# A change to a kernel

A Trainium2 kernel in raw Bass. Each change is traced through the code before it is run; then its result is given, and at the end why.

## The inputs

From the reference program:

~~~python
kernel_name = 'mk_dlrm_tower_d1_rec_r8_1a3c7e'
~~~

The reference program's inputs, by name, type and shape:

~~~text
dense_ctx: float32 [1024, 16]
ids: int32 [1024, 32]
tbl_0: float32 [12500, 64]
tbl_1: float32 [1000, 64]
tbl_2: float32 [1250, 64]
tbl_3: float32 [12500, 64]
tbl_4: float32 [1250, 64]
tbl_5: float32 [1250, 64]
tbl_6: float32 [125000, 64]
tbl_7: float32 [1250, 64]
tbl_8: float32 [1250, 64]
tbl_9: float32 [1250, 64]
tbl_10: float32 [1250, 64]
tbl_11: float32 [1250, 64]
tbl_12: float32 [1250, 64]
tbl_13: float32 [125000, 64]
tbl_14: float32 [12500, 64]
tbl_15: float32 [1250, 64]
tbl_16: float32 [125000, 64]
tbl_17: float32 [1250, 64]
tbl_18: float32 [1250, 64]
tbl_19: float32 [1000, 64]
tbl_20: float32 [12500, 64]
tbl_21: float32 [12500, 64]
tbl_22: float32 [12500, 64]
tbl_23: float32 [1000, 64]
tbl_24: float32 [1250, 64]
tbl_25: float32 [1250, 64]
tbl_26: float32 [12500, 64]
tbl_27: float32 [1000, 64]
tbl_28: float32 [1000, 64]
tbl_29: float32 [1000, 64]
tbl_30: float32 [1250, 64]
tbl_31: float32 [1250, 64]
W_top1: float32 [512, 512]
b_top1: float32 [512]
W_top2: float32 [512, 256]
b_top2: float32 [256]
W_top3: float32 [256, 1]
L0_rec_kernel: float32 [64, 496, 64]
~~~

## The kernel

This version passes the check below.

~~~python
import concourse.bass as bass
from concourse import mybir
from contextlib import ExitStack
BATCH, FIELDS, EMBED, DENSE = 1024, 32, 64, 16
H1, H2 = 512, 256
P = 128
PAIRS = FIELDS * (FIELDS - 1) // 2
TILES = BATCH // P
QUARTERS = TILES // 2
QB = 2 * P
PACKS = FIELDS // 2
GROUP = 4
GROUPS = PACKS // GROUP
GW = 2 * GROUP * EMBED
W = 4 * P
RING = 12
XRING = 2 * PACKS
TRING = 3
ARING = 6
F_UNITS = [(k, j) for k in range(GROUP, PACKS) for j in range(k // GROUP)]
B_UNITS = [(g, part) for g in range(GROUPS) for part in range(2)]
NF, NBU = len(F_UNITS), len(B_UNITS)
BURST = 6
FRING = 2 * BURST
ROUNDS = NF // BURST
LAST = TILES * ROUNDS
CELLS = (
    ([(6, f) for f in range(6)] + [(0, 1)],
     [(7, f) for f in range(7)]),
    ([(2, 0), (2, 1), (2, 3)] + [(4, f) for f in range(4)],
     [(3, 0), (3, 1), (5, 4)] + [(5, f) for f in range(4)]),
)
NCELLS = 7
CW = NCELLS * EMBED
GROUP_SUMS = 2 * 2 * NCELLS
def passes(part, n):
    out = []
    for cell, (field, _) in enumerate(CELLS[part][n]):
        if out and out[-1][0] == field:
            out[-1][2] += 1
        else:
            out.append([field, cell, 1])
    return out
COL, GROUP_COLS, PACK_COLS, _at = {}, [], {}, 0
for _k in range(PACKS):
    if _k % GROUP == 0:
        _begin = _at
        for _part in range(2):
            COL[_k // GROUP, _part] = slice(_at, _at + CW)
            _at += CW
        GROUP_COLS.append(slice(_begin, _at))
    _begin = _at
    for _m in range(_k // GROUP * GROUP):
        COL["F", _k, _m] = slice(_at, _at + P)
        _at += P
    PACK_COLS[_k] = slice(_begin, _at)
KCOLS = _at
def z_slot(u, n):
    at = 2 * u + n
    return at % 3, at // 3
def units_of(t):
    feature = [("F", t, u) for u in range(NF)]
    batch = [("B", t, u) for u in range(NBU)]
    if t < 2:
        out = []
        for x in feature:
            k, j = F_UNITS[x[2]]
            if k % GROUP == 0 and j == 0:
                out += batch[2 * (k // GROUP - 1):2 * (k // GROUP)]
            out.append(x)
        return out + batch[-2:]
    if t < TILES - 1:
        every = NF // NBU
        return [x for n in range(NBU) for x in batch[n:n + 1] + feature[every * n:every * (n + 1)]]
    return [x for n in range(NBU) for x in batch[n:n + 1] + feature[n:n + 1]] + feature[NBU:]
UNITS = [x for t in range(TILES) for x in units_of(t)]
COUNT = {unit: n + 1 for n, unit in enumerate(UNITS)}
TILE_DONE = [max(COUNT["F", t, NF - 1], COUNT["B", t, NBU - 1]) for t in range(TILES)]
ROUND_DONE = [COUNT["F", r // ROUNDS, (r % ROUNDS + 1) * BURST - 1] for r in range(LAST)]
def first_use(p):
    t, k = divmod(p, PACKS)
    g = k // GROUP
    uses = [COUNT["F", t, F_UNITS.index((k, 0))]] if g else []
    return min(uses + [COUNT["B", t, 2 * g]]) - 1
def fills_of(t):
    base, begin = t * PACKS, t * (NF + NBU)
    groups = [tuple(range(base + g, base + g + GROUP)) for g in range(0, PACKS, GROUP)]
    if t == 0:
        return [(groups[0], 0)] + [((p,), first_use(p) - 1) for p in range(base + GROUP, base + PACKS)]
    if t == 1:
        pairs = [(p, p + 1) for p in range(base + GROUP, base + PACKS, 2)]
        return [(groups[0], begin - 2)] + [(pair, first_use(pair[0]) - 2) for pair in pairs]
    if t == 2:
        pairs = [(p, p + 1) for p in range(base + GROUP, base + PACKS, 2)]
        return [(groups[0], begin - 4)] + [(pair, begin + n) for pair, n in zip(pairs, (-1, 1, 5, 9, 15, 22))]
    if t == 3:
        return [(packs, begin + n) for packs, n in zip(groups, (-12, -4, 2, 12))]
    return [(packs, begin + (g - 2) * 8 - 4) for g, packs in enumerate(groups)]
FILLS = [(at, packs) for t in range(TILES) for packs, at in fills_of(t)]
FILL_OF = {p: j for j, (_, packs) in enumerate(FILLS) for p in packs}
TURN_LAG, PIECE_LAG, PIECE_STEP = 16, 24, 8
PIECES = 4
PIECE_BANKS = (2, 2, 2, 1)
PER_QUARTER = sum(PIECE_BANKS)
def schedule():
    at = []
    for n, unit in enumerate(UNITS):
        at.append((n, 2, unit))
    for j, (n, packs) in enumerate(FILLS):
        at.append((n, 1, ("fill", j)))
    for r in range(LAST - 1):
        at.append((min(ROUND_DONE[r] + (3 if r < 2 * ROUNDS else 8), len(UNITS)), 0.5 if r < 2 * ROUNDS else 0.8, ("sums", r)))
    for q in range(QUARTERS):
        done = 2 * (q + 1) * (NF + NBU)
        at.append((min(done + TURN_LAG, len(UNITS)), 0.3, ("turn", q)))
        if q < QUARTERS - 1:
            at += [(done + PIECE_LAG + PIECE_STEP * piece, 0.2, ("piece", q, piece)) for piece in range(PIECES)]
    return [x for _, _, x in sorted(at, key=lambda x: x[:2])]
SCHEDULE = schedule()
def piece_count(q, piece):
    return q * PER_QUARTER + sum(PIECE_BANKS[:piece + 1])
PREP_COUNT = {use: n + 1 for n, use in enumerate(x for x in SCHEDULE if x[0] in ("fill", "turn"))}
TURNS = [x for x in SCHEDULE if x[0] in ("F", "B", "piece")] + [("piece", QUARTERS - 1, piece) for piece in range(PIECES)]
TURN_OF = {who: a for a, who in enumerate(TURNS)}
def scalar_schedule():
    out, halves, units = [], [], 0
    for x in SCHEDULE:
        if x[0] in ("F", "B"):
            units += 1
            if halves and (units % 2 == 0 or x[1] == TILES - 1 and units % 4 == 1):
                out.append(halves.pop(0))
            if x[0] == "B":
                halves += [("half", x[1], x[2], n) for n in range(2)]
        else:
            if x[0] == "turn":
                out += halves
                halves = []
            out.append(x)
    return out
SCALAR_SCHEDULE = scalar_schedule()
def build(nc, ids, tables, kmat, dense, w1, b1, w2, b2, w3, sel, ident, y):
    fp32, i32 = mybir.dt.float32, mybir.dt.int32
    ALU, ACT = mybir.AluOpType, mybir.ActivationFunctionType
    ctx = ExitStack()
    with ctx:
        def sb(name, shape, dt=fp32):
            return ctx.enter_context(nc.sbuf_tensor(name, shape, dt))
        def sem(name):
            return ctx.enter_context(nc.semaphore(name))
        ids_sb = sb("ids_sb", [P, BATCH // P, FIELDS], i32)
        ident_sb = sb("ident_sb", [P, P])
        sel_sb = sb("sel_sb", [P, 62])
        w1_sb = sb("w1_sb", [P, 4, H1])
        w2_sb = sb("w2_sb", [P, H1 // P, H2])
        w3_sb = sb("w3_sb", [P, H2 // P])
        b1_sb = sb("b1_sb", [P, H1 // P])
        b2_sb = sb("b2_sb", [P, H2 // P])
        k_sb = sb("k_sb", [P, KCOLS])
        raw = sb("raw", [P, RING, GW])
        xt = sb("xt", [P, XRING, P])
        prod = sb("prod", [P, FRING, 2, W])
        prod_a = sb("prod_a", [P, ARING, 2, CW])
        zb = sb("zb", [P, TILES, P])
        zt = sb("zt", [P, 3, QB])
        zbt = sb("zbt", [P, QB])
        h1 = sb("h1", [P, H1 // P, QB])
        h2 = sb("h2", [P, H2 // P, QB])
        y_sb = sb("y_sb", [1, 2, QB])
        t_ps = ctx.enter_context(nc.psum_tensor("t_ps", [P, TRING, 2, W], fp32))
        prep_ps = ctx.enter_context(nc.psum_tensor("prep_ps", [P, W], fp32))
        z_ps = ctx.enter_context(nc.psum_tensor("z_ps", [P, W], fp32))
        ids_in, ident_in, sel_in, weights_in = sem("ids_in"), sem("ident_in"), sem("sel_in"), sem("weights_in")
        dense_in = sem("dense_in")
        group_in = [sem(f"group_in{g}") for g in range(GROUPS)]
        k_in = {k: sem(f"k_in{k}") for k in range(GROUP, PACKS)}
        gathered = [sem(f"gathered{s}") for s in range(RING * GROUP)]
        prep_done, prep_copied = sem("prep_done"), sem("prep_copied")
        t_done, prod_done, summed, z_copied = sem("t_done"), sem("prod_done"), sem("summed"), sem("z_copied")
        reduced = sem("reduced")
        layer_done, layer_copied = sem("layer_done"), sem("layer_copied")
        y_stored = [sem(f"y_stored{n}") for n in range(2)]
        block = ctx.enter_context(nc.Block())
        def slot_of(t, k):
            return (t * PACKS + k) % XRING
        def pack_copied(t, k):
            return PREP_COUNT["fill", FILL_OF[t * PACKS + k]]
        def nth(t, u):
            return t * NBU + u
        @block.sync
        def _(sp):
            sp.dma_start(ids_sb[:], ids).then_inc(ids_in, 16)
            sp.dma_start(sel_sb[:], sel).then_inc(sel_in, 16)
            for k in range(PACKS):
                if k == GROUP + 6:
                    sp.wait_ge(prep_done, PREP_COUNT["fill", FILL_OF[0]])
                if k >= 3 * GROUP:
                    sp.wait_ge(prep_done, PREP_COUNT["fill", FILL_OF[k - 2 * GROUP]])
                if k % GROUP == 0:
                    cols = GROUP_COLS[k // GROUP]
                    sp.dma_start(k_sb[:, cols], kmat[:, cols]).then_inc(group_in[k // GROUP], 16)
                if k >= GROUP:
                    cols = PACK_COLS[k]
                    sp.dma_start(k_sb[:, cols], kmat[:, cols]).then_inc(k_in[k], 16)
        @block.gpsimd
        def _(pool):
            pool.wait_ge(ids_in, 16)
            for p in range(TILES * PACKS):
                t, k = divmod(p, PACKS)
                n, at = divmod(p, GROUP)
                if n >= RING and at == 0:
                    pool.wait_ge(prod_done, COUNT["B", (n - RING) // GROUPS, 2 * ((n - RING) % GROUPS) + 1])
                for f in range(2):
                    begin = (2 * at + f) * EMBED
                    nc.gpsimd.indirect_dma_start(
                        raw[:, n % RING, begin:begin + EMBED], None, tables[2 * k + f],
                        bass.IndirectOffsetOnAxis(ap=ids_sb[:, t, 2 * k + f:2 * k + f + 1], axis=0),
                    ).then_inc(gathered[n % RING * GROUP + at], 16)
        @block.scalar
        def _(act):
            act.dma_start(ident_sb[:], ident).then_inc(ident_in, 16)
            act.dma_start(zb[:, :, GROUPS * GROUP_SUMS:P], dense).then_inc(dense_in, 16)
            def load_weights():
                for dst, src in ((w1_sb, w1), (w2_sb, w2), (w3_sb, w3), (b1_sb, b1), (b2_sb, b2)):
                    act.dma_start(dst[:], src).then_inc(weights_in, 16)
            def copy_fill(j):
                act.wait_ge(prep_done, PREP_COUNT["fill", j])
                packs = FILLS[j][1]
                t, n = packs[0] // PACKS, len(packs)
                if t >= 2:
                    act.wait_ge(prod_done, TILE_DONE[t - 2])
                s = packs[0] % XRING
                nc.scalar.activation(xt[:, s:s + n, :], prep_ps[:, 0:n * P], ACT.Copy).then_inc(prep_copied, 1)
            def copy_turned(q):
                act.wait_ge(prep_done, PREP_COUNT["turn", q])
                if q:
                    act.wait_ge(layer_done, piece_count(q - 1, 1))
                nc.scalar.activation(zbt[:], prep_ps[:, 0:QB], ACT.Copy).then_inc(prep_copied, 1)
            def copy_z(t):
                q, half = divmod(t, 2)
                act.wait_ge(summed, (t + 1) * ROUNDS)
                if q:
                    act.wait_ge(layer_done, piece_count(q - 1, 1))
                nc.scalar.activation(zt[:, :, half * P:(half + 1) * P], z_ps[:, 0:3 * P], ACT.Copy).then_inc(z_copied, 1)
            def sum_half(t, u, n):
                g, part = B_UNITS[u]
                own = nth(t, u) % ARING
                act.wait_ge(prod_done, COUNT["B", t, u])
                begin = g * GROUP_SUMS + (2 * part + n) * NCELLS
                for f in range(NCELLS):
                    cells = prod_a[:, own, n, f * EMBED:(f + 1) * EMBED]
                    last = nc.scalar.activation(cells, cells, ACT.Copy, accum_out=zb[:, t, begin + f:begin + f + 1])
                if n:
                    last.then_inc(reduced, 1)
            def copy_layer(q, piece):
                slot = TURN_OF["piece", q, piece] % TRING
                if q == 0 and piece == 0:
                    act.wait_ge(weights_in, 80)
                for n in range(PIECE_BANKS[piece]):
                    act.wait_ge(layer_done, piece_count(q, piece) - PIECE_BANKS[piece] + n + 1)
                    if piece < 2:
                        m = 2 * piece + n
                        nc.scalar.activation(h1[:, m, :], t_ps[:, slot, n, 0:QB], ACT.Relu,
                                             bias=b1_sb[:, m:m + 1]).then_inc(layer_copied, 1)
                    elif piece == 2:
                        nc.scalar.activation(h2[:, n, :], t_ps[:, slot, n, 0:QB], ACT.Relu,
                                             bias=b2_sb[:, n:n + 1]).then_inc(layer_copied, 1)
                    else:
                        if q >= 2:
                            act.wait_ge(y_stored[q % 2], 16 * (q // 2))
                        nc.scalar.activation(y_sb[:, q % 2, :], t_ps[0:1, slot, 0, 0:QB],
                                             ACT.Copy).then_inc(layer_copied, 1)
                if piece == PIECES - 1:
                    act.wait_ge(layer_copied, piece_count(q, piece))
                    act.dma_start(y[:, q * QB:(q + 1) * QB], y_sb[:, q % 2, :]).then_inc(y_stored[q % 2], 16)
            for x in SCALAR_SCHEDULE:
                if x[0] == "fill":
                    copy_fill(x[1])
                elif x[0] == "half":
                    sum_half(*x[1:])
                elif x[0] == "turn":
                    copy_turned(x[1])
                elif x[0] == "piece":
                    copy_layer(*x[1:])
                elif x[0] == "sums" and x[1] % ROUNDS == ROUNDS - 1:
                    copy_z(x[1] // ROUNDS)
                    if x[1] == ROUNDS - 1:
                        load_weights()
            copy_z(TILES - 1)
            for piece in range(PIECES):
                copy_layer(QUARTERS - 1, piece)
            for n in range(2):
                act.wait_ge(y_stored[n], 16 * QUARTERS // 2)
        @block.vector
        def _(dve):
            def feature_multiply(t, u):
                r = t * ROUNDS + u // BURST
                slot, own, here = TURN_OF["F", t, u] % TRING, (t * NF + u) % FRING, slot_of(t, F_UNITS[u][0])
                if r >= 2 and u % BURST == 0:
                    dve.wait_ge(summed, r - 1)
                dve.wait_ge(t_done, COUNT["F", t, u])
                nc.vector.tensor_tensor(prod[:, own].rearrange("p n (m b) -> p (n m) b", b=P),
                                        t_ps[:, slot].rearrange("p n (m b) -> p (n m) b", b=P),
                                        xt[:, here:here + 1, :].broadcast_to([P, 2 * GROUP, P]),
                                        ALU.mult).then_inc(prod_done, 1)
            def batch_multiply(t, u):
                g, part = B_UNITS[u]
                out = prod_a[:, nth(t, u) % ARING]
                product = t_ps[:, TURN_OF["B", t, u] % TRING]
                rows = raw[:, (t * GROUPS + g) % RING, :]
                if nth(t, u) >= ARING:
                    dve.wait_ge(reduced, nth(t, u) - ARING + 1)
                dve.wait_ge(t_done, COUNT["B", t, u])
                def cells_times(cell, cells, fields):
                    cols = slice(cell * EMBED, (cell + cells) * EMBED)
                    return nc.vector.tensor_tensor(
                        out[:, :, cols], product[:, :, cols],
                        rows[:, fields * EMBED:(fields + cells) * EMBED].unsqueeze(1).broadcast_to([P, 2, cells * EMBED]),
                        ALU.mult)
                if part == 0:
                    cells_times(0, 6, 0)
                    cell, other = slice(6 * EMBED, CW), rows[:, EMBED:7 * EMBED].rearrange(
                        "p (c w) -> p c w", w=EMBED)[:, 0:6:5, :]
                else:
                    cells_times(0, 2, 0)
                    cells_times(3, 4, 0)
                    cell, other = slice(2 * EMBED, 3 * EMBED), rows[:, 3 * EMBED:5 * EMBED].rearrange(
                        "p (c w) -> p c w", w=EMBED)
                nc.vector.tensor_tensor(out[:, :, cell], product[:, :, cell], other, ALU.mult).then_inc(prod_done, 1)
            for kind, t, u in UNITS:
                if kind == "F":
                    feature_multiply(t, u)
                else:
                    batch_multiply(t, u)
        @block.tensor
        def _(pe):
            def take_turn(a):
                if a >= TRING:
                    who = TURNS[a - TRING]
                    if who[0] == "piece":
                        pe.wait_ge(layer_copied, piece_count(*who[1:]))
                    else:
                        pe.wait_ge(prod_done, COUNT[who])
                return a % TRING
            def feature_transform(t, u):
                k, j = F_UNITS[u]
                slot = take_turn(TURN_OF["F", t, u])
                pe.wait_ge(prep_copied, pack_copied(t, k))
                if t == 0:
                    pe.wait_ge(k_in[k], 16)
                for i in range(GROUP):
                    cols, x = COL["F", k, GROUP * j + i], slot_of(t, GROUP * j + i)
                    for n in range(2):
                        rows = slice(n * EMBED, (n + 1) * EMBED)
                        last = nc.tensor.matmul(t_ps[:, slot, n, i * P:(i + 1) * P], k_sb[rows, cols], xt[rows, x, :],
                                                start=True, stop=True)
                last.then_inc(t_done, 1)
            def batch_transform(t, u):
                g, part = B_UNITS[u]
                product = t_ps[:, take_turn(TURN_OF["B", t, u])]
                pe.wait_ge(prep_copied, pack_copied(t, GROUP * g + GROUP - 1))
                if t == 0:
                    pe.wait_ge(group_in[g], 16)
                for x in range(2):
                    for n in range(2):
                        todo, rows = passes(part, n), slice(n * EMBED, (n + 1) * EMBED)
                        if x < len(todo):
                            field, cell, cells = todo[x]
                            begin = COL[g, part].start + cell * EMBED
                            last = nc.tensor.matmul(product[:, n, cell * EMBED:(cell + cells) * EMBED],
                                                    xt[rows, slot_of(t, GROUP * g + field // 2), :],
                                                    k_sb[rows, begin:begin + cells * EMBED], start=True, stop=True)
                last.then_inc(t_done, 1)
            def transpose_fill(j):
                if PREP_COUNT["fill", j] > 1:
                    pe.wait_ge(prep_copied, PREP_COUNT["fill", j] - 1)
                for n, p in enumerate(FILLS[j][1]):
                    group, at = divmod(p, GROUP)
                    pe.wait_ge(gathered[group % RING * GROUP + at], 32 * (group // RING + 1))
                    last = nc.tensor.transpose(prep_ps[:, n * P:(n + 1) * P],
                                               raw[:, group % RING, at * P:(at + 1) * P], ident_sb[:])
                last.then_inc(prep_done, 1)
            def turn_sums(q):
                pe.wait_ge(prep_copied, PREP_COUNT["turn", q] - 1)
                pe.wait_ge(reduced, 2 * (q + 1) * NBU)
                if q == 0:
                    pe.wait_ge(dense_in, 16)
                for half in range(2):
                    last = nc.tensor.transpose(prep_ps[:, half * P:(half + 1) * P], zb[:, 2 * q + half, :], ident_sb[:])
                last.then_inc(prep_done, 1)
            def feature_sums(r):
                t, at = divmod(r, ROUNDS)
                pe.wait_ge(prod_done, ROUND_DONE[r])
                if r == 0:
                    pe.wait_ge(sel_in, 16)
                if at == 0 and t:
                    pe.wait_ge(z_copied, t)
                three = [(u, n) for u in range(at * BURST, (at + 1) * BURST) for n in range(2)]
                for x in range(0, len(three), 3):
                    for u, n in three[x:x + 3]:
                        group, pos = z_slot(u, n)
                        weights, src = sel_sb[:, 30 - 2 * pos:62 - 2 * pos], prod[:, (t * NF + u) % FRING, n, :]
                        nc.tensor.matmul(z_ps[32 * group:32 * group + 32, 0:3 * P], weights, src[:, 0:3 * P],
                                         start=(pos == 0), stop=(pos == 15))
                        last = nc.tensor.matmul(z_ps[3 * 32:P, group * P:(group + 1) * P], weights, src[:, 3 * P:W],
                                                start=(pos == 0 and group == 0), stop=(pos == 15 and group == 2))
                last.then_inc(summed, 1)
            def z_part(q, m, part, half=None):
                slot, n = TURN_OF["piece", q, m // 2] % TRING, m % 2
                cols = slice(0, QB) if half is None else slice(half * P, (half + 1) * P)
                z = zt[:, part, cols] if part < 3 else zbt[:, cols]
                return nc.tensor.matmul(t_ps[:, slot, n, cols], w1_sb[:, part, m * P:(m + 1) * P], z,
                                        start=(part == 3), stop=(part == 2 and half != 0))
            def last_layers(q):
                pe.wait_ge(prep_copied, PREP_COUNT["turn", q])
                pe.wait_ge(z_copied, TILES - 1)
                for piece in range(2):
                    take_turn(TURN_OF["piece", q, piece])
                    for m in (2 * piece, 2 * piece + 1):
                        z_part(q, m, 3)
                        for part in range(3):
                            z_part(q, m, part, 0)
                feature_sums(LAST - 1)
                pe.wait_ge(z_copied, TILES)
                for m in range(H1 // P):
                    for part in range(3):
                        last = z_part(q, m, part, 1)
                    last.then_inc(layer_done, 1)
                for piece in range(2, PIECES):
                    layer(q, piece)
            def layer(q, piece):
                slot = take_turn(TURN_OF["piece", q, piece])
                if piece == 0:
                    pe.wait_ge(z_copied, 2 * q + 2)
                    pe.wait_ge(prep_copied, PREP_COUNT["turn", q])
                    if q == 0:
                        pe.wait_ge(weights_in, 80)
                if piece < 2:
                    for m in (2 * piece, 2 * piece + 1):
                        for part in (3, 0, 1, 2):
                            last = z_part(q, m, part)
                        last.then_inc(layer_done, 1)
                elif piece == 2:
                    for n in range(2):
                        for t in range(H1 // P):
                            if n == 0:
                                pe.wait_ge(layer_copied, q * PER_QUARTER + t + 1)
                            last = nc.tensor.matmul(t_ps[:, slot, n, 0:QB], w2_sb[:, t, n * P:(n + 1) * P], h1[:, t, :],
                                                    start=(t == 0), stop=(t == H1 // P - 1))
                        last.then_inc(layer_done, 1)
                else:
                    for t in range(H2 // P):
                        pe.wait_ge(layer_copied, q * PER_QUARTER + H1 // P + t + 1)
                        last = nc.tensor.matmul(t_ps[0:1, slot, 0, 0:QB], w3_sb[:, t:t + 1], h2[:, t, :],
                                                start=(t == 0), stop=(t == H2 // P - 1))
                    last.then_inc(layer_done, 1)
            pe.wait_ge(ident_in, 16)
            for x in SCHEDULE:
                if x[0] == "fill":
                    transpose_fill(x[1])
                elif x[0] == "F":
                    feature_transform(*x[1:])
                elif x[0] == "B":
                    batch_transform(*x[1:])
                elif x[0] == "sums":
                    feature_sums(x[1])
                elif x[0] == "turn":
                    turn_sums(x[1])
                else:
                    layer(*x[1:])
            last_layers(QUARTERS - 1)
def kernel(dense_ctx, ids, W_top1, b_top1, W_top2, b_top2, W_top3, L0_rec_kernel, **tables):
    import numpy as np
    import concourse.bacc as bacc
    from concourse.bass_utils import run_bass_kernel_spmd
    def pair(i, j):
        return i * (2 * FIELDS - 1 - i) // 2 + (j - i - 1)
    k_epf = np.ascontiguousarray(np.asarray(L0_rec_kernel).transpose(2, 1, 0))
    w1 = np.asarray(W_top1)
    kmat = np.zeros((P, KCOLS), k_epf.dtype)
    w1_rows = np.zeros((4, P, H1), w1.dtype)
    sel = np.zeros((P, 62), np.float32)
    sel[:EMBED, 30] = 1
    sel[EMBED:, 31] = 1
    for u, (k, j) in enumerate(F_UNITS):
        for n in range(2):
            group, pos = z_slot(u, n)
            for i in range(GROUP):
                begin = COL["F", k, GROUP * j + i].start
                tile, row = (i, 32 * group + 2 * pos) if i < 3 else (group, 3 * 32 + 2 * pos)
                for c in range(2):
                    p = pair(2 * (GROUP * j + i) + n, 2 * k + c)
                    kmat[n * EMBED:(n + 1) * EMBED, begin + c * EMBED:begin + (c + 1) * EMBED] = k_epf[:, p]
                    w1_rows[tile, row + c] = w1[p]
    for g, part in B_UNITS:
        for n in range(2):
            rows, base = slice(n * EMBED, (n + 1) * EMBED), 2 * GROUP * g
            for cell, (field, other) in enumerate(CELLS[part][n]):
                p = pair(base + min(field, other), base + max(field, other))
                begin = COL[g, part].start + cell * EMBED
                kmat[rows, begin:begin + EMBED] = k_epf[:, p] if field < other else k_epf[:, p].T
                w1_rows[3, g * GROUP_SUMS + (2 * part + n) * NCELLS + cell] = w1[p]
    w1_rows[3, GROUPS * GROUP_SUMS:] = w1[PAIRS:]
    def tiles(a):
        a = np.asarray(a)
        return np.ascontiguousarray(a.reshape(-1, P, a.shape[1]).transpose(1, 0, 2))
    arrays = {
        "ids": tiles(ids),
        "kmat": kmat,
        "dense": tiles(dense_ctx),
        "w1": np.ascontiguousarray(w1_rows.transpose(1, 0, 2)),
        "b1": np.ascontiguousarray(np.asarray(b_top1).reshape(-1, P).T),
        "w2": tiles(W_top2),
        "b2": np.ascontiguousarray(np.asarray(b_top2).reshape(-1, P).T),
        "w3": np.ascontiguousarray(np.asarray(W_top3).reshape(-1, P).T),
        "sel": sel,
        "ident": np.eye(P, dtype=np.float32),
    }
    for f in range(FIELDS):
        arrays[f"tbl_{f}"] = np.ascontiguousarray(tables[f"tbl_{f}"])
    nc = bacc.Bacc("TRN2", target_bir_lowering=False, num_devices=1)
    aps = {n: nc.dram_tensor(n, a.shape, mybir.dt.from_np(a.dtype), kind="ExternalInput").ap()
           for n, a in arrays.items()}
    y = nc.dram_tensor("y", (1, BATCH), mybir.dt.float32, kind="ExternalOutput").ap()
    build(nc, tables=[aps.pop(f"tbl_{f}") for f in range(FIELDS)], y=y, **aps)
    r = run_bass_kernel_spmd(nc, [arrays], core_ids=[0])
    return r.results[0]["y"].reshape(BATCH, 1)
~~~

## The check

Each version is built for the chip and then run in the instruction-level simulator with its race detector on. The run must end, and the outputs must be finite and agree with the reference within bounds. A version can fail by a data race, a semaphore race, a deadlock, NaN or inf, wrong values, a read of memory that it has not written, or a refusal by the build. The simulator fills memory that was never written with NaN and refuses most reads of bytes that still belong to an earlier tile. The race detector takes semaphore waits and drains, with what follows from them, as order. Queue order serves between TensorE's matmuls and transposes, except in the row-tile case below; on another engine it does not order a compute instruction's write after an earlier compute instruction's read, whatever the distance. It also counts as data races, when nothing orders them, two engines on one PSUM bank and 32-partition quadrant, reads included; two matmuls from different row tiles of one tiling mode into one bank and quadrant; and two Pool instructions in which different Q7 cores both read or both write the same 16 partitions, the cores being counted from each operand's start partition. A wait on an engine's compute instruction covers its earlier compute instructions. Most reads of SBUF or PSUM bytes last written under another tensor's name are refused, padding included.

## Change 1, to the kernel above

~~~diff
--- before.py
+++ after.py
@@ -16,14 +16,18 @@
 RING = 12
 XRING = 2 * PACKS
 TRING = 3
-ARING = 6
-F_UNITS = [(k, j) for k in range(GROUP, PACKS) for j in range(k // GROUP)]
+ARING = 7
+_UNITS = [(k, j) for k in range(GROUP, PACKS) for j in range(k // GROUP)]
+CROSS_UNITS = _UNITS[1::3]
+F_UNITS = [x for n, x in enumerate(_UNITS) if n % 3 != 1]
 B_UNITS = [(g, part) for g in range(GROUPS) for part in range(2)]
-NF, NBU = len(F_UNITS), len(B_UNITS)
-BURST = 6
+NF, NC, NBU = len(F_UNITS), len(CROSS_UNITS), len(B_UNITS)
+NU = NF + NC + NBU
+BURST = 4
 FRING = 2 * BURST
 ROUNDS = NF // BURST
 LAST = TILES * ROUNDS
+ZBLOCKS = 2
 CELLS = (
     ([(6, f) for f in range(6)] + [(0, 1)],
      [(7, f) for f in range(7)]),
@@ -50,40 +54,54 @@
             _at += CW
         GROUP_COLS.append(slice(_begin, _at))
     _begin = _at
-    for _m in range(_k // GROUP * GROUP):
-        COL["F", _k, _m] = slice(_at, _at + P)
-        _at += P
+    for _j in range(_k // GROUP):
+        if (_k, _j) in CROSS_UNITS:
+            COL["C", _k, _j] = slice(_at, _at + W)
+            _at += W
+        else:
+            for _m in range(GROUP * _j, GROUP * (_j + 1)):
+                COL["F", _k, _m] = slice(_at, _at + P)
+                _at += P
     PACK_COLS[_k] = slice(_begin, _at)
 KCOLS = _at
-def z_slot(u, n):
-    at = 2 * u + n
-    return at % 3, at // 3
+def z_slot(u, n, half):
+    at = (2 * u + n) * 2 + half
+    return at % 4, at // 4
 def units_of(t):
     feature = [("F", t, u) for u in range(NF)]
+    cross = [("C", t, u) for u in range(NC)]
     batch = [("B", t, u) for u in range(NBU)]
     if t < 2:
-        out = []
-        for x in feature:
-            k, j = F_UNITS[x[2]]
-            if k % GROUP == 0 and j == 0:
-                out += batch[2 * (k // GROUP - 1):2 * (k // GROUP)]
-            out.append(x)
-        return out + batch[-2:]
+        return sorted(batch + cross + feature, key=last_pack)
+    mixed = [x for n in range(NC) for x in (cross[n], feature[2 * n], batch[n], feature[2 * n + 1])]
     if t < TILES - 1:
-        every = NF // NBU
-        return [x for n in range(NBU) for x in batch[n:n + 1] + feature[every * n:every * (n + 1)]]
-    return [x for n in range(NBU) for x in batch[n:n + 1] + feature[n:n + 1]] + feature[NBU:]
+        return mixed
+    return [x for n in range(NC) for x in (cross[n], batch[n], feature[n])] + feature[NC:]
+def last_pack(unit):
+    kind, t, u = unit
+    if kind == "B":
+        return GROUP * B_UNITS[u][0] + GROUP - 1
+    return F_UNITS[u][0] if kind == "F" else CROSS_UNITS[u][0]
 UNITS = [x for t in range(TILES) for x in units_of(t)]
 COUNT = {unit: n + 1 for n, unit in enumerate(UNITS)}
-TILE_DONE = [max(COUNT["F", t, NF - 1], COUNT["B", t, NBU - 1]) for t in range(TILES)]
+TILE_DONE = [NU * (t + 1) for t in range(TILES)]
 ROUND_DONE = [COUNT["F", r // ROUNDS, (r % ROUNDS + 1) * BURST - 1] for r in range(LAST)]
 def first_use(p):
     t, k = divmod(p, PACKS)
-    g = k // GROUP
-    uses = [COUNT["F", t, F_UNITS.index((k, 0))]] if g else []
-    return min(uses + [COUNT["B", t, 2 * g]]) - 1
+    return min(COUNT[unit] for unit in units_of(t) if last_pack(unit) >= k) - 1 if t < 2 else None
+def group_free(t, g):
+    return max([COUNT["B", t, 2 * g + 1]] + [COUNT["C", t, u] for u, (_, j) in enumerate(CROSS_UNITS) if j == g])
+def vector_sums(unit):
+    kind, t, u = unit
+    if kind == "B":
+        return ()
+    return (0, 1) if u % VSTEP == 0 else (1,)
+VSTEP = 4
+SIDE = [x for x in UNITS if x[0] != "F"]
+NTH = {unit: n for n, unit in enumerate(SIDE)}
+VECTOR_COUNT = {x: n + 1 for n, x in enumerate((*unit, n) for unit in SIDE for n in vector_sums(unit))}
 def fills_of(t):
-    base, begin = t * PACKS, t * (NF + NBU)
+    base, begin = t * PACKS, t * NU
     groups = [tuple(range(base + g, base + g + GROUP)) for g in range(0, PACKS, GROUP)]
     if t == 0:
         return [(groups[0], 0)] + [((p,), first_use(p) - 1) for p in range(base + GROUP, base + PACKS)]
@@ -92,13 +110,14 @@
         return [(groups[0], begin - 2)] + [(pair, first_use(pair[0]) - 2) for pair in pairs]
     if t == 2:
         pairs = [(p, p + 1) for p in range(base + GROUP, base + PACKS, 2)]
-        return [(groups[0], begin - 4)] + [(pair, begin + n) for pair, n in zip(pairs, (-1, 1, 5, 9, 15, 22))]
+        return [(groups[0], begin - 4)] + [(pair, begin + n) for pair, n in zip(pairs, (-2, 0, 2, 6, 11, 17))]
     if t == 3:
         return [(packs, begin + n) for packs, n in zip(groups, (-12, -4, 2, 12))]
     return [(packs, begin + (g - 2) * 8 - 4) for g, packs in enumerate(groups)]
 FILLS = [(at, packs) for t in range(TILES) for packs, at in fills_of(t)]
 FILL_OF = {p: j for j, (_, packs) in enumerate(FILLS) for p in packs}
 TURN_LAG, PIECE_LAG, PIECE_STEP = 16, 24, 8
+SUMS_LAG = 5
 PIECES = 4
 PIECE_BANKS = (2, 2, 2, 1)
 PER_QUARTER = sum(PIECE_BANKS)
@@ -109,9 +128,9 @@
     for j, (n, packs) in enumerate(FILLS):
         at.append((n, 1, ("fill", j)))
     for r in range(LAST - 1):
-        at.append((min(ROUND_DONE[r] + (3 if r < 2 * ROUNDS else 8), len(UNITS)), 0.5 if r < 2 * ROUNDS else 0.8, ("sums", r)))
+        at.append((min(ROUND_DONE[r] + (3 if r < 2 * ROUNDS else SUMS_LAG), len(UNITS)), 0.5 if r < 2 * ROUNDS else 0.8, ("sums", r)))
     for q in range(QUARTERS):
-        done = 2 * (q + 1) * (NF + NBU)
+        done = 2 * (q + 1) * NU
         at.append((min(done + TURN_LAG, len(UNITS)), 0.3, ("turn", q)))
         if q < QUARTERS - 1:
             at += [(done + PIECE_LAG + PIECE_STEP * piece, 0.2, ("piece", q, piece)) for piece in range(PIECES)]
@@ -120,24 +139,33 @@
 def piece_count(q, piece):
     return q * PER_QUARTER + sum(PIECE_BANKS[:piece + 1])
 PREP_COUNT = {use: n + 1 for n, use in enumerate(x for x in SCHEDULE if x[0] in ("fill", "turn"))}
-TURNS = [x for x in SCHEDULE if x[0] in ("F", "B", "piece")] + [("piece", QUARTERS - 1, piece) for piece in range(PIECES)]
+TURNS = [x for x in SCHEDULE if x[0] in ("F", "C", "B", "piece")] + [("piece", QUARTERS - 1, piece) for piece in range(PIECES)]
 TURN_OF = {who: a for a, who in enumerate(TURNS)}
 def scalar_schedule():
-    out, halves, units = [], [], 0
+    out, banks, units = [], [], 0
     for x in SCHEDULE:
-        if x[0] in ("F", "B"):
+        if x[0] in ("F", "C", "B"):
             units += 1
-            if halves and (units % 2 == 0 or x[1] == TILES - 1 and units % 4 == 1):
-                out.append(halves.pop(0))
-            if x[0] == "B":
-                halves += [("half", x[1], x[2], n) for n in range(2)]
+            if banks and units % 8 in HALF_AT:
+                out.append(banks.pop(0))
+            if x[0] != "F":
+                banks += [("sum", *x, n) for n in range(2) if n not in vector_sums(x)]
         else:
             if x[0] == "turn":
-                out += halves
-                halves = []
+                out += banks
+                banks = []
             out.append(x)
     return out
+HALF_AT = (0, 1, 2, 4, 5, 6)
 SCALAR_SCHEDULE = scalar_schedule()
+SCALAR_COUNT = {x[1:]: n + 1 for n, x in enumerate(x for x in SCALAR_SCHEDULE if x[0] == "sum")}
+def tile_sums(t, counts):
+    return max(n for x, n in counts.items() if x[1] <= t)
+def side_cells(unit):
+    kind, _, u = unit
+    if kind == "C":
+        return 2 * GROUP, P + u * 4 * GROUP
+    return NCELLS, B_UNITS[u][0] * GROUP_SUMS + 2 * B_UNITS[u][1] * NCELLS
 def build(nc, ids, tables, kmat, dense, w1, b1, w2, b2, w3, sel, ident, y):
     fp32, i32 = mybir.dt.float32, mybir.dt.int32
     ALU, ACT = mybir.AluOpType, mybir.ActivationFunctionType
@@ -159,10 +187,10 @@
         raw = sb("raw", [P, RING, GW])
         xt = sb("xt", [P, XRING, P])
         prod = sb("prod", [P, FRING, 2, W])
-        prod_a = sb("prod_a", [P, ARING, 2, CW])
-        zb = sb("zb", [P, TILES, P])
-        zt = sb("zt", [P, 3, QB])
-        zbt = sb("zbt", [P, QB])
+        prod_a = sb("prod_a", [P, ARING, 2, W])
+        zb = sb("zb", [P, TILES, 2 * P])
+        zt = sb("zt", [P, ZBLOCKS, QB])
+        zbt = sb("zbt", [P, 2, QB])
         h1 = sb("h1", [P, H1 // P, QB])
         h2 = sb("h2", [P, H2 // P, QB])
         y_sb = sb("y_sb", [1, 2, QB])
@@ -176,7 +204,7 @@
         gathered = [sem(f"gathered{s}") for s in range(RING * GROUP)]
         prep_done, prep_copied = sem("prep_done"), sem("prep_copied")
         t_done, prod_done, summed, z_copied = sem("t_done"), sem("prod_done"), sem("summed"), sem("z_copied")
-        reduced = sem("reduced")
+        scalar_summed, vector_summed = sem("scalar_summed"), sem("vector_summed")
         layer_done, layer_copied = sem("layer_done"), sem("layer_copied")
         y_stored = [sem(f"y_stored{n}") for n in range(2)]
         block = ctx.enter_context(nc.Block())
@@ -184,8 +212,6 @@
             return (t * PACKS + k) % XRING
         def pack_copied(t, k):
             return PREP_COUNT["fill", FILL_OF[t * PACKS + k]]
-        def nth(t, u):
-            return t * NBU + u
         @block.sync
         def _(sp):
             sp.dma_start(ids_sb[:], ids).then_inc(ids_in, 16)
@@ -208,7 +234,7 @@
                 t, k = divmod(p, PACKS)
                 n, at = divmod(p, GROUP)
                 if n >= RING and at == 0:
-                    pool.wait_ge(prod_done, COUNT["B", (n - RING) // GROUPS, 2 * ((n - RING) % GROUPS) + 1])
+                    pool.wait_ge(prod_done, group_free(*divmod(n - RING, GROUPS)))
                 for f in range(2):
                     begin = (2 * at + f) * EMBED
                     nc.gpsimd.indirect_dma_start(
@@ -234,23 +260,22 @@
                 act.wait_ge(prep_done, PREP_COUNT["turn", q])
                 if q:
                     act.wait_ge(layer_done, piece_count(q - 1, 1))
-                nc.scalar.activation(zbt[:], prep_ps[:, 0:QB], ACT.Copy).then_inc(prep_copied, 1)
+                nc.scalar.activation(zbt[:].rearrange("p n b -> p (n b)"), prep_ps[:], ACT.Copy).then_inc(prep_copied, 1)
             def copy_z(t):
                 q, half = divmod(t, 2)
                 act.wait_ge(summed, (t + 1) * ROUNDS)
                 if q:
                     act.wait_ge(layer_done, piece_count(q - 1, 1))
-                nc.scalar.activation(zt[:, :, half * P:(half + 1) * P], z_ps[:, 0:3 * P], ACT.Copy).then_inc(z_copied, 1)
-            def sum_half(t, u, n):
-                g, part = B_UNITS[u]
-                own = nth(t, u) % ARING
-                act.wait_ge(prod_done, COUNT["B", t, u])
-                begin = g * GROUP_SUMS + (2 * part + n) * NCELLS
-                for f in range(NCELLS):
-                    cells = prod_a[:, own, n, f * EMBED:(f + 1) * EMBED]
-                    last = nc.scalar.activation(cells, cells, ACT.Copy, accum_out=zb[:, t, begin + f:begin + f + 1])
-                if n:
-                    last.then_inc(reduced, 1)
+                nc.scalar.activation(zt[:, :, half * P:(half + 1) * P], z_ps[:, 0:ZBLOCKS * P], ACT.Copy).then_inc(z_copied, 1)
+            def sum_bank(*who):
+                unit, n = who[:3], who[3]
+                cells, begin = side_cells(unit)
+                act.wait_ge(prod_done, COUNT[unit])
+                for f in range(cells):
+                    product = prod_a[:, NTH[unit] % ARING, n, f * EMBED:(f + 1) * EMBED]
+                    at = begin + n * cells + f
+                    last = nc.scalar.activation(product, product, ACT.Copy, accum_out=zb[:, unit[1], at:at + 1])
+                last.then_inc(scalar_summed, 1)
             def copy_layer(q, piece):
                 slot = TURN_OF["piece", q, piece] % TRING
                 if q == 0 and piece == 0:
@@ -275,8 +300,8 @@
             for x in SCALAR_SCHEDULE:
                 if x[0] == "fill":
                     copy_fill(x[1])
-                elif x[0] == "half":
-                    sum_half(*x[1:])
+                elif x[0] == "sum":
+                    sum_bank(*x[1:])
                 elif x[0] == "turn":
                     copy_turned(x[1])
                 elif x[0] == "piece":
@@ -302,14 +327,31 @@
                                         t_ps[:, slot].rearrange("p n (m b) -> p (n m) b", b=P),
                                         xt[:, here:here + 1, :].broadcast_to([P, 2 * GROUP, P]),
                                         ALU.mult).then_inc(prod_done, 1)
+            def side_slot(unit):
+                n = NTH[unit]
+                if n >= ARING:
+                    there = [SCALAR_COUNT[(*SIDE[n - ARING], bank)] for bank in range(2)
+                             if bank not in vector_sums(SIDE[n - ARING])]
+                    if there:
+                        dve.wait_ge(scalar_summed, max(there))
+                dve.wait_ge(t_done, COUNT[unit])
+                return prod_a[:, n % ARING], t_ps[:, TURN_OF[unit] % TRING]
+            def cross_multiply(t, u):
+                out, product = side_slot(("C", t, u))
+                rows = raw[:, (t * GROUPS + CROSS_UNITS[u][1]) % RING, :]
+                nc.vector.tensor_tensor(out, product, rows.unsqueeze(1).broadcast_to([P, 2, W]),
+                                        ALU.mult).then_inc(prod_done, 1)
+            def vector_sum(unit, n):
+                cells, begin = side_cells(unit)
+                dve.wait_ge(prod_done, COUNT[unit])
+                nc.vector.tensor_reduce(zb[:, unit[1], begin + n * cells:begin + (n + 1) * cells],
+                                        prod_a[:, NTH[unit] % ARING, n, 0:cells * EMBED].rearrange(
+                                            "p (c w) -> p c w", w=EMBED),
+                                        mybir.AxisListType.X, ALU.add).then_inc(vector_summed, 1)
             def batch_multiply(t, u):
                 g, part = B_UNITS[u]
-                out = prod_a[:, nth(t, u) % ARING]
-                product = t_ps[:, TURN_OF["B", t, u] % TRING]
+                out, product = side_slot(("B", t, u))
                 rows = raw[:, (t * GROUPS + g) % RING, :]
-                if nth(t, u) >= ARING:
-                    dve.wait_ge(reduced, nth(t, u) - ARING + 1)
-                dve.wait_ge(t_done, COUNT["B", t, u])
                 def cells_times(cell, cells, fields):
                     cols = slice(cell * EMBED, (cell + cells) * EMBED)
                     return nc.vector.tensor_tensor(
@@ -326,11 +368,18 @@
                     cell, other = slice(2 * EMBED, 3 * EMBED), rows[:, 3 * EMBED:5 * EMBED].rearrange(
                         "p (c w) -> p c w", w=EMBED)
                 nc.vector.tensor_tensor(out[:, :, cell], product[:, :, cell], other, ALU.mult).then_inc(prod_done, 1)
-            for kind, t, u in UNITS:
+            due = []
+            for unit in UNITS:
+                kind, t, u = unit
                 if kind == "F":
                     feature_multiply(t, u)
+                elif kind == "C":
+                    cross_multiply(t, u)
                 else:
                     batch_multiply(t, u)
+                for who in due:
+                    vector_sum(*who)
+                due = [(unit, n) for n in vector_sums(unit)] if kind != "F" else []
         @block.tensor
         def _(pe):
             def take_turn(a):
@@ -370,6 +419,17 @@
                                                     xt[rows, slot_of(t, GROUP * g + field // 2), :],
                                                     k_sb[rows, begin:begin + cells * EMBED], start=True, stop=True)
                 last.then_inc(t_done, 1)
+            def cross_transform(t, u):
+                k, j = CROSS_UNITS[u]
+                product = t_ps[:, take_turn(TURN_OF["C", t, u])]
+                pe.wait_ge(prep_copied, pack_copied(t, k))
+                if t == 0:
+                    pe.wait_ge(k_in[k], 16)
+                for n in range(2):
+                    rows = slice(n * EMBED, (n + 1) * EMBED)
+                    last = nc.tensor.matmul(product[:, n, :], xt[rows, slot_of(t, k), :], k_sb[rows, COL["C", k, j]],
+                                            start=True, stop=True)
+                last.then_inc(t_done, 1)
             def transpose_fill(j):
                 if PREP_COUNT["fill", j] > 1:
                     pe.wait_ge(prep_copied, PREP_COUNT["fill", j] - 1)
@@ -381,11 +441,15 @@
                 last.then_inc(prep_done, 1)
             def turn_sums(q):
                 pe.wait_ge(prep_copied, PREP_COUNT["turn", q] - 1)
-                pe.wait_ge(reduced, 2 * (q + 1) * NBU)
+                pe.wait_ge(scalar_summed, tile_sums(2 * q + 1, SCALAR_COUNT))
+                pe.wait_ge(vector_summed, tile_sums(2 * q + 1, VECTOR_COUNT))
                 if q == 0:
                     pe.wait_ge(dense_in, 16)
-                for half in range(2):
-                    last = nc.tensor.transpose(prep_ps[:, half * P:(half + 1) * P], zb[:, 2 * q + half, :], ident_sb[:])
+                for part in range(2):
+                    for half in range(2):
+                        begin = part * QB + half * P
+                        last = nc.tensor.transpose(prep_ps[:, begin:begin + P],
+                                                   zb[:, 2 * q + half, part * P:(part + 1) * P], ident_sb[:])
                 last.then_inc(prep_done, 1)
             def feature_sums(r):
                 t, at = divmod(r, ROUNDS)
@@ -394,35 +458,35 @@
                     pe.wait_ge(sel_in, 16)
                 if at == 0 and t:
                     pe.wait_ge(z_copied, t)
-                three = [(u, n) for u in range(at * BURST, (at + 1) * BURST) for n in range(2)]
-                for x in range(0, len(three), 3):
-                    for u, n in three[x:x + 3]:
-                        group, pos = z_slot(u, n)
-                        weights, src = sel_sb[:, 30 - 2 * pos:62 - 2 * pos], prod[:, (t * NF + u) % FRING, n, :]
-                        nc.tensor.matmul(z_ps[32 * group:32 * group + 32, 0:3 * P], weights, src[:, 0:3 * P],
-                                         start=(pos == 0), stop=(pos == 15))
-                        last = nc.tensor.matmul(z_ps[3 * 32:P, group * P:(group + 1) * P], weights, src[:, 3 * P:W],
-                                                start=(pos == 0 and group == 0), stop=(pos == 15 and group == 2))
+                for u in range(at * BURST, (at + 1) * BURST):
+                    for n in range(2):
+                        for half in range(2):
+                            group, pos = z_slot(u, n, half)
+                            last = nc.tensor.matmul(z_ps[32 * group:32 * group + 32, 0:ZBLOCKS * P],
+                                                    sel_sb[:, 30 - 2 * pos:62 - 2 * pos],
+                                                    prod[:, (t * NF + u) % FRING, n, half * QB:(half + 1) * QB],
+                                                    start=(pos == 0), stop=(pos == 15))
                 last.then_inc(summed, 1)
             def z_part(q, m, part, half=None):
                 slot, n = TURN_OF["piece", q, m // 2] % TRING, m % 2
                 cols = slice(0, QB) if half is None else slice(half * P, (half + 1) * P)
-                z = zt[:, part, cols] if part < 3 else zbt[:, cols]
+                z = zt[:, part, cols] if part < ZBLOCKS else zbt[:, part - ZBLOCKS, cols]
                 return nc.tensor.matmul(t_ps[:, slot, n, cols], w1_sb[:, part, m * P:(m + 1) * P], z,
-                                        start=(part == 3), stop=(part == 2 and half != 0))
+                                        start=(part == ZBLOCKS), stop=(part == ZBLOCKS - 1 and half != 0))
             def last_layers(q):
                 pe.wait_ge(prep_copied, PREP_COUNT["turn", q])
                 pe.wait_ge(z_copied, TILES - 1)
                 for piece in range(2):
                     take_turn(TURN_OF["piece", q, piece])
                     for m in (2 * piece, 2 * piece + 1):
-                        z_part(q, m, 3)
-                        for part in range(3):
+                        for part in range(ZBLOCKS, 4):
+                            z_part(q, m, part)
+                        for part in range(ZBLOCKS):
                             z_part(q, m, part, 0)
                 feature_sums(LAST - 1)
                 pe.wait_ge(z_copied, TILES)
                 for m in range(H1 // P):
-                    for part in range(3):
+                    for part in range(ZBLOCKS):
                         last = z_part(q, m, part, 1)
                     last.then_inc(layer_done, 1)
                 for piece in range(2, PIECES):
@@ -436,7 +500,7 @@
                         pe.wait_ge(weights_in, 80)
                 if piece < 2:
                     for m in (2 * piece, 2 * piece + 1):
-                        for part in (3, 0, 1, 2):
+                        for part in (2, 3, 0, 1):
                             last = z_part(q, m, part)
                         last.then_inc(layer_done, 1)
                 elif piece == 2:
@@ -459,6 +523,8 @@
                     transpose_fill(x[1])
                 elif x[0] == "F":
                     feature_transform(*x[1:])
+                elif x[0] == "C":
+                    cross_transform(*x[1:])
                 elif x[0] == "B":
                     batch_transform(*x[1:])
                 elif x[0] == "sums":
@@ -483,14 +549,20 @@
     sel[EMBED:, 31] = 1
     for u, (k, j) in enumerate(F_UNITS):
         for n in range(2):
-            group, pos = z_slot(u, n)
             for i in range(GROUP):
+                group, pos = z_slot(u, n, i // 2)
                 begin = COL["F", k, GROUP * j + i].start
-                tile, row = (i, 32 * group + 2 * pos) if i < 3 else (group, 3 * 32 + 2 * pos)
+                tile, row = i % 2, 32 * group + 2 * pos
                 for c in range(2):
                     p = pair(2 * (GROUP * j + i) + n, 2 * k + c)
                     kmat[n * EMBED:(n + 1) * EMBED, begin + c * EMBED:begin + (c + 1) * EMBED] = k_epf[:, p]
                     w1_rows[tile, row + c] = w1[p]
+    for u, (k, j) in enumerate(CROSS_UNITS):
+        for n in range(2):
+            for m in range(2 * GROUP):
+                p, begin = pair(2 * GROUP * j + m, 2 * k + n), COL["C", k, j].start + m * EMBED
+                kmat[n * EMBED:(n + 1) * EMBED, begin:begin + EMBED] = k_epf[:, p].T
+                w1_rows[3, u * 4 * GROUP + n * 2 * GROUP + m] = w1[p]
     for g, part in B_UNITS:
         for n in range(2):
             rows, base = slice(n * EMBED, (n + 1) * EMBED), 2 * GROUP * g
@@ -498,8 +570,8 @@
                 p = pair(base + min(field, other), base + max(field, other))
                 begin = COL[g, part].start + cell * EMBED
                 kmat[rows, begin:begin + EMBED] = k_epf[:, p] if field < other else k_epf[:, p].T
-                w1_rows[3, g * GROUP_SUMS + (2 * part + n) * NCELLS + cell] = w1[p]
-    w1_rows[3, GROUPS * GROUP_SUMS:] = w1[PAIRS:]
+                w1_rows[2, g * GROUP_SUMS + (2 * part + n) * NCELLS + cell] = w1[p]
+    w1_rows[2, GROUPS * GROUP_SUMS:] = w1[PAIRS:]
     def tiles(a):
         a = np.asarray(a)
         return np.ascontiguousarray(a.reshape(-1, P, a.shape[1]).transpose(1, 0, 2))
~~~

### Trace

1. The diff, hunk by hunk.
 - Constants: `ARING` 6 to 7, 24 units split into `F_UNITS` and `CROSS_UNITS`, `BURST` 4.
 - `COL`, `z_slot`, `units_of`, `last_pack`, `first_use`, `group_free`, `vector_sums`: layout and order.
 - `fills_of`, `SUMS_LAG`, `schedule`, `TURNS`, `scalar_schedule`, `SCALAR_COUNT`, `side_cells`: schedules and counts.
 - Buffers `prod_a`, `zb`, `zt`, `zbt` reshaped; `reduced` becomes `scalar_summed` and `vector_summed`.
 - Pool: wait for a raw slot. Scalar: `copy_turned`, `copy_z`, `sum_bank`.
 - Vector: `side_slot`, `cross_multiply`, `vector_sum`, `due`.
 - PE: `cross_transform`, `turn_sums`, `feature_sums`, `z_part`, `last_layers`, `layer`.
 - Host: `kmat` and `w1_rows`.

2. Numbers. `_UNITS` has 4+8+12 = 24 entries. Indices 1,4,...,22 give cross units (5,0),(8,0),(9,1),(11,0),(12,1),(13,1),(14,1),(15,1). So NF=16, NC=8, NBU=8, NU=32, FRING=8, ROUNDS=4, LAST=32. `VSTEP`, `HALF_AT` and `last_pack` are bound before the first call that uses them. Space: `prod` falls by 16 KiB; `prod_a` and `zb` grow by about 11 KiB together.

3. Does each product land on its weight row? `z_slot` runs over 64 values: group 0..3, pos 0..15, so all 128 rows of `z_ps[:, 0:256]` are written. `half` takes prod columns for i=2·half and 2·half+1; the host uses `tile, row = i % 2`, which agrees. The start flag comes at pos 0 in each of four quadrants, and the Trainium skill makes the PSUM zero region bank × quadrant, so no group's start clears another. All have K=128: column tiles, not row tiles.

4. Cross arithmetic. The matmul contracts field 2k+n and leaves (m,e) of field 8j+m; the host stores `k_epf[:, p].T` with `pair(8j+m, 2k+n)`, smaller field first. The multiply takes raw group j. Sums go to zb column 128+16u+8n+m, and `w1_rows[3, u*16 + n*8 + m]` matches. B sums fill 0..111, dense 112..127. zb is fully written, so the transposes meet no NaN. Transposes fill prep columns part·256+half·128, the layout of `zbt[:, part, half]`. `z_part` takes parts 2,3 from `zbt`, starts at 2 and ends at 1 in `layer`; `last_layers` starts with 2 over both halves, then 3, 0, 1.

5. Raw data for cross. Does the multiply of (15,1) read gathered bytes? PE waits for pack 15's fill only, but group 1's transposes, each behind its `gathered` wait, lie earlier on PE; t_done follows from them. Reuse: `group_free` takes the maximum over the B unit and cross units with that j, so group 1 waits for (15,1), three tiles before. PE's own raw reads precede B's t_done. Closed.

6. Fill times. Tile 0 unit order: B,B,F(4,0),C(5,0),F(6,0),B,B,F(7,0),C(8,0),F(8,1),... Pack 4's fill is at 1 before index 2; pack 15's at 26 before index 27. Tile 2: C(5,0) at index 0, pair (4,5) at −2; C(8,0) index 4, fill 2; F(10,0) index 11, fill 6; C(12,1) index 16, fill 11; C(14,1) index 24, fill 17. Tile 3: pack 8 at 2 before 4; pack 12 at 12 before 16. Tile 7: C(12,1) index 12, fill 4. `TILE_DONE` counts all 32 units, so xt slots are not overwritten under a cross matmul.

7. Rounds. Round r's first F waits `summed` ≥ r−1. Tile 0 rounds end at 10,18,24,32; F8 at count 20 needs sums 0, placed at 13; F12 at 26 needs sums 1, at 21. Middle tiles: the end of a round plus 5 falls before the second next round begins, 10 counts later. Tile 7: rounds end at 12,24,28,32; F12 at count 29 needs round 1's sums at 29. PE issues that transform, which needs only unit 26, and then the sums, which need 24. No cycle. Sums 30 land at 256, after turn 3, which does not need them.

8. Scalar backlog: could DVE wait on a sum that stands behind a fill needing DVE? Middle tiles add 22 banks and offer 24 pops; the list never exceeds about 2. Tile 1 reaches 5. Tile 7 adds 22 banks in 24 units with 18 pops: 2,3,4,5,6 and 7 at count 23. Slot reuse comes seven side units later, about 10 units; a bank is popped within about 8, and PE can run three units beyond DVE. Turn flushes the list before `copy_turned`; turn q's own banks precede it on Scalar. Closed.

9. Vector sums. `due` is emitted after the following multiply; could the last be dropped? Tile 7 ends in nine F units, so no. Emission order is SIDE order, which is `VECTOR_COUNT`. The reduce waits `prod_done` ≥ `COUNT[unit]`, which closes the read after write that the Trainium skill says DVE's queue does not give.

10. The write after the reduce's read: of the sums, `side_slot` waits only for the scalar ones, and the two-bank C units have none. Does anything order the multiply of side n after the DVE reduce of side n−7? The multiply at count c waits `t_done` c; PE's `take_turn` waited `prod_done` of c−3. The reduce of a unit at c−7 or before is issued after the multiply at c−6 at the latest and before c−5, so the wait on c−3 covers it. With a piece three turns back, PE waits `layer_copied` there, but the preceding turn already waited on unit c−3, and PE's queue carries that on. Closed by `pe.wait_ge(prod_done, COUNT[who])`.

11. Scalar and vector share a C slot, but on different banks n; accum columns differ too. `scalar_summed` rises on each bank's last activation, in `SCALAR_COUNT` order. Each semaphore has one incrementing engine.

12. PSUM. `cross_transform` sends rows 0–63 to bank 0 and 64–127 to bank 1 of its slot, as F and B do, so no two row tiles share a bank. Each matmul has N=512, one bank. `prep_ps` is filled by up to four transposes after the previous `prep_copied`. `z_ps` is rewritten after `z_copied` ≥ t. zt and zbt are overwritten after `layer_done` of piece 1; copy_z(2) stands at 101, that piece at 96.

13. Operand legality. `tensor_reduce` takes [P,8,64] from SBUF along X to [P,8]; the cross multiply has one PSUM input and one SBUF input. All start at partition 0, fp32.

14. Weighing: no fault was found. The riskiest new access is the DVE rewrite of a `prod_a` slot after DVE's own reduce, closed by the t_done and prod_done chain of step 10. The remaining doubt lies in the scalar backlog of tile 7. The forecast is a pass.

Verdict before the run: it passes the check (chance of passing: 88 in 100).

### Result

The version passed the check.

## Why change 1 passed

A near version deadlocked:

~~~text
DeadlockException: Deadlock detected!
simulate(): machine quiescent with 52 timeline(s) still parked — deadlock:
  core 0 I-1291: parked on SemWait { wait: SyncWait { sync_type: semaphore, id: 173, ant_name: Some("summed"), wait_mode: sem_ge_imm, wait_value: Some(8), wait_reg: None }, receive_overhead_ns: 8 }
  core 0 I-2780: parked on SemWait { wait: SyncWait { sync_type: semaphore, id: 171, ant_name: Some("t_done"), wait_mode: sem_ge_imm, wait_value: Some(66), wait_reg: None }, receive_overhead_ns: 7 }
[cut]
~~~

From that version to this one:

~~~diff
--- before.py
+++ after.py
@@ -18,6 +18,7 @@
 TRING = 3
 ARING = 7
-CROSS_UNITS = [(k, k // GROUP - 1) for k in range(GROUP, 3 * GROUP)]
-F_UNITS = [(k, j) for k in range(GROUP, PACKS) for j in range(k // GROUP) if (k, j) not in CROSS_UNITS]
+_UNITS = [(k, j) for k in range(GROUP, PACKS) for j in range(k // GROUP)]
+CROSS_UNITS = _UNITS[1::3]
+F_UNITS = [x for n, x in enumerate(_UNITS) if n % 3 != 1]
 B_UNITS = [(g, part) for g in range(GROUPS) for part in range(2)]
 NF, NC, NBU = len(F_UNITS), len(CROSS_UNITS), len(B_UNITS)
@@ -56,5 +57,5 @@
     for _j in range(_k // GROUP):
         if (_k, _j) in CROSS_UNITS:
-            COL["C", _k] = slice(_at, _at + W)
+            COL["C", _k, _j] = slice(_at, _at + W)
             _at += W
         else:
@@ -110,5 +111,5 @@
     if t == 2:
         pairs = [(p, p + 1) for p in range(base + GROUP, base + PACKS, 2)]
-        return [(groups[0], begin - 4)] + [(pair, begin + n) for pair, n in zip(pairs, (-1, 1, 5, 9, 15, 22))]
+        return [(groups[0], begin - 4)] + [(pair, begin + n) for pair, n in zip(pairs, (-2, 0, 2, 6, 11, 17))]
     if t == 3:
         return [(packs, begin + n) for packs, n in zip(groups, (-12, -4, 2, 12))]
@@ -427,5 +428,5 @@
                 for n in range(2):
                     rows = slice(n * EMBED, (n + 1) * EMBED)
-                    last = nc.tensor.matmul(product[:, n, :], xt[rows, slot_of(t, k), :], k_sb[rows, COL["C", k]],
+                    last = nc.tensor.matmul(product[:, n, :], xt[rows, slot_of(t, k), :], k_sb[rows, COL["C", k, j]],
                                             start=True, stop=True)
                 last.then_inc(t_done, 1)
@@ -560,5 +561,5 @@
         for n in range(2):
             for m in range(2 * GROUP):
-                p, begin = pair(2 * GROUP * j + m, 2 * k + n), COL["C", k].start + m * EMBED
+                p, begin = pair(2 * GROUP * j + m, 2 * k + n), COL["C", k, j].start + m * EMBED
                 kmat[n * EMBED:(n + 1) * EMBED, begin:begin + EMBED] = k_epf[:, p].T
                 w1_rows[3, u * 4 * GROUP + n * 2 * GROUP + m] = w1[p]
~~~

Each fill must stand before its first user on TensorE's queue, because the unit waits for a copy whose transpose runs on that same queue; `SCHEDULE` fixes the order. The skill says matmuls start and complete in program order, so the queue cannot skip ahead. This rule comes from the code.

In the near version `F_UNITS` begins with (8,0). Tile 2 begins at 64, so F(2,0) has index 65 and count 66. With offsets `(-1, 1, 5, 9, 15, 22)` the pair (8,9) fills at 69. PE therefore stops at `pe.wait_ge(prep_copied, pack_copied(t, k))` with the needed transpose behind it. The message shows `t_done` 66 parked, which is that unit's multiply. It also shows `summed` 8: sums 7 stand at 64+3 = 67, behind the stuck unit, and the waiter is likely `copy_z(1)`. The text names no engine and part of it is cut.

This version splits with `_UNITS[1::3]` and fills tile 2 at `(-2, 0, 2, 6, 11, 17)`. First users are C(5,0) at 0, F(6,0) at 3, C(8,0) at 4, F(10,0) at 11, C(12,1) at 16 and C(14,1) at 24, all after their fills. With the old offsets, the fill of (8,9) at 5 would follow C(8,0) at 4 (not run).

On a chip. No chip run of this version is shown, and a pass in the simulator leaves that open.

The trace in hindsight. The forecast was right. Step 6 decided it: it set tile 2's fills against their first users, "C(8,0) index 4, fill 2; F(10,0) index 11, fill 6", and carried the test to tiles 3 and 7. That is the relation the near version broke. Step 14 ranked the `prod_a` rewrite as riskiest instead; its chain in step 10 holds, including the piece case. Recounts of rounds, banks and space agree. The run settles, for the simulator, the doubt over tile 7's scalar backlog, whose list does reach 7 at count 23; step 8 used approximate lags there ("within about 8"), and the run ended. No step rested on left-out lines.

To carry over. When a change reorders units on an in-order TensorE queue while fill times are hand-written offsets, recompute each pack's first user per tile and check that its transpose is queued before it.
